# A change to a kernel

A Trainium2 kernel in Tile. Each change is traced through the code before it is run; then its result is given, and at the end why.

## The inputs

From the reference program:

~~~python
kernel_name = 'mk_gnn_preln_d1_gnn_r8_719f78'
~~~

The reference program's inputs, by name, type and shape:

~~~text
x: float32 [12500, 128]
src: int32 [212500]
dst: int32 [212500]
edge_attr_128: float32 [212500, 128]
edge_weight1: float32 [212500, 1]
L0_gnn_Wq: float32 [128, 128]
L0_gnn_bq: float32 [128]
L0_gnn_Wk: float32 [128, 128]
L0_gnn_bk: float32 [128]
L0_gnn_Wv: float32 [128, 128]
L0_gnn_bv: float32 [128]
L0_gnn_Wo: float32 [128, 128]
L0_gnn_bo: float32 [128]
L0_gnn_lam: float32 []
~~~

## The kernel

This version passes the check below. Parts that the changes do not touch are left out, as marked.

~~~python
from contextlib import ExitStack
import concourse.bass as bass
import concourse.tile as tile
from concourse import mybir
from concourse._compat import with_exitstack
F32 = mybir.dt.float32
BF = mybir.dt.bfloat16
I32 = mybir.dt.int32
AF = mybir.ActivationFunctionType
ALU = mybir.AluOpType
AX = mybir.AxisListType
PSUM = bass.MemoryType.PSUM
# ... lines 13 to 18 left out
FAR = 1e30
@with_exitstack
def general_path(ctx: ExitStack, tc: tile.TileContext, x, src, dst, edge_attr,
                              edge_weight, Wq, bq, Wk, bk, Wv, bv, Wo, bo, lam, out):
    nc = tc.nc
    N, F = x.shape
    E = src.shape[0]
    P = 128
# ... lines 27 to 40 left out
    consts = ctx.enter_context(tc.tile_pool(name="consts", bufs=1))
    dram = ctx.enter_context(tc.tile_pool(name="dram", bufs=1, space=DRAM))
    q_table = dram.tile([NH * P, F], F32, name="q_table")
# ... lines 44 to 46 left out
    nc.gpsimd.iota(jp, pattern=[[1, P]], base=0, channel_multiplier=-1)
    ident = consts.tile([P, P], F32, name="ident")
    nc.vector.tensor_scalar(ident, jp, 0.0, None, op0=ALU.is_equal)
# ... lines 50 to 52 left out
    nc.vector.tensor_scalar(ident_hi, ident, float(P), None, op0=ALU.mult)
# ... lines 54 to 58 left out
    nc.gpsimd.iota(slots, pattern=[[1, P]], base=0, channel_multiplier=0,
                   allow_small_or_imprecise_dtypes=True)
# ... lines 61 to 67 left out
    end = consts.tile([P, NH], F32, name="end")
# ... lines 69 to 72 left out
    for lo in range(0, NH, NPART):
        hi = min(lo + NPART, NH - 1)
# ... lines 75 to 89 left out
        for w, to in ((Wq, wqv[:, 0, :]), (Wv, wqv[:, 1, :]), (Wk, wk), (Wo, wo)):
            w_in = wload.tile([P, F], F32, name="w_in")
# ... lines 92 to 99 left out
    src_i = edges.tile([P, J + 1], I32, name="src_i")
    dst_i = edges.tile([P, J + 1], I32, name="dst_i")
    att = edges.tile([P, J + 1], F32, name="att")
    dst_f = edges.tile([P, J + 1], F32, name="dst_f")
    lo_b = edges.tile([P, J + 1], BF, name="lo_b")
    hi_b = edges.tile([P, J + 1], BF, name="hi_b")
    with tc.tile_pool(name="prep", bufs=1) as prep:
        nc.vector.memset(dst_i[:, J:], 0)
        per_edge(dst, dst_i)
        part = prep.tile([P, J + 1], I32, name="part")
# ... lines 110 to 112 left out
        part = prep.tile([P, J + 1], I32, name="part2")
        nc.vector.tensor_single_scalar(part, dst_i, 7, op=ALU.logical_shift_right)
        nc.vector.tensor_copy(hi_b, part)
        per_edge(src, src_i)
        weight = prep.tile([P, J + 1], F32, name="weight")
        nc.vector.memset(weight[:, J:], 1.0)
        per_edge(edge_weight.rearrange("e o -> (e o)"), weight)
        lam_sb = prep.tile([P, 1], F32, name="lam_sb")
        nc.sync.dma_start(lam_sb, lam[None, :].to_broadcast([P, 1]))
        nc.gpsimd.tensor_tensor(att, weight, lam_sb.to_broadcast([P, J + 1]), op=ALU.pow)
        blank = prep.tile([P, C * R], F32, name="blank")
# ... lines 124 to 135 left out
    with tc.tile_pool(name="node", bufs=2) as node, \
# ... lines 137 to 139 left out
        for lo in range(0, NH, NPART):
            mean = node.tile([P, NPART, 2], F32, name="mean")
            inv = node.tile([P, NPART, 1], F32, name="inv")
            for i in range(NPART):
                stats = node.tile([P, 6], F32, name="stats", bufs=4)
# ... lines 145 to 153 left out
                h_ps = node_ps.tile([P, P], F32, name="h_ps")
# ... lines 155 to 172 left out
        upto = hist.tile([P, NH], F32, name="upto", bufs=1)
        nc.vector.tensor_tensor_scan(upto, degree, zeros, 0.0, op0=ALU.add, op1=ALU.add)
        before_ps = hist_ps.tile([P, 1], F32, name="before_ps")
        nc.tensor.matmul(before_ps, later, upto[:, NH - 1:NH], start=True, stop=True)
        before = hist.tile([P, 1], F32, name="before", bufs=1)
        nc.vector.tensor_copy(before, before_ps)
        nc.vector.tensor_scalar(end, upto, before, None, op0=ALU.add)
# ... lines 180 to 192 left out
    with tc.tile_pool(name="work", bufs=3) as work, \
            tc.tile_pool(name="tables", bufs=3) as tables, \
            tc.tile_pool(name="edge_ps", bufs=1, space=PSUM) as edge_ps:
# ... lines 196 to 203 left out
            qq = work.tile([P, B, 2, F], F32, name="qq", bufs=4)
# ... lines 205 to 225 left out
            at = work.tile([P, 2, B], F32, name="at")
# ... lines 227 to 270 left out
    W = 512
    NB = W // P
    lists = ordered.rearrange("(g s e c) r -> s e g (c r)", g=4, s=NS, e=P)
    kept = states.rearrange("(g s e c) r -> s e g c r", g=4, s=NS, e=P)
    with tc.tile_pool(name="scan", bufs=2) as scan, \
            tc.tile_pool(name="scan_ps", bufs=2, space=PSUM) as scan_ps, \
            tc.tile_pool(name="back_ps", bufs=2, space=PSUM) as back_ps:
# ... lines 278 to 283 left out
                weight = scan.tile([P, NB, 4 * R], F32, name="weight")
# ... lines 285 to 308 left out
                far = scan.tile([P, W], F32, name="far")
# ... lines 310 to 314 left out
                keep = scan.tile([P, W], F32, name="keep")
# ... lines 316 to 331 left out
                    t_ps = back_ps.tile([P, NB, 4, R], F32, name="t_ps")
# ... lines 333 to 338 left out
    with tc.tile_pool(name="ends", bufs=1) as ends, \
            tc.tile_pool(name="fin", bufs=2) as fin, \
            tc.tile_pool(name="fin_ps", bufs=2, space=PSUM) as fin_ps:
# ... lines 342 to 344 left out
        some = ends.tile([P, NH], F32, name="some")
        nc.vector.tensor_scalar(some, degree, 0.0, None, op0=ALU.is_gt)
# ... lines 347 to 355 left out
        rows = to_rows(ends, spot, [P, 4, NH], "rows")
        for lo in range(0, NH, NFIN):
            st = fin.tile([P, NFIN, 4, 3 * R], F32, name="st", bufs=3)
# ... lines 359 to 364 left out
            top = fin.tile([P, NFIN, LOG], F32, name="top")
# ... lines 366 to 399 left out
            for i in range(0, NFIN, B):
                nb = min(B, NFIN - i)
                h_ps = fin_ps.tile([P, B, P], F32, name="h_ps")
# ... lines 403 to 415 left out
            hi = min(lo + NFIN, NH - 1)
# ... lines 417 to 420 left out
def ordered_path(ctx: ExitStack, tc: tile.TileContext, flag, x, src, dst, edge_attr, edge_weight,
                 Wq, bq, Wk, bk, Wv, bv, Wo, bo, lam, out):
    nc = tc.nc
    N, F = x.shape
    E = src.shape[0]
    P = 128
    NI = -(-N // P)
    NP = P * NI
    BE, JN = 512, 4
    NB = -(-E // BE)
    S = 5
    T = (NB + S - 1) // S
    G = T - 1
    RB = 4
    RW = NB // RB
    RC = RB * BE
    EL = E - (NB - 1) * BE
    assert S * G + 1 == NB and NB % RB == 0 and EL % JN == 0
    W = 38
    K3 = 3 * W
    H3 = 3 * HEADS
    R = S * H3
    HEAD = 64
    NU, CU = NI // 2, 7
    CH = 2 * CU
    UN = 2 * P
# ... lines 447 to 452 stand in the diff
                and (s == S - 1 or UN * u <= START * (s + 1) + NEAR)]
    def stored_at(u):
        of = parts_of(u)
        t = -(-(UN * (u + 1) + NEAR - START * of[0]) // RATE)
        return t + 2 if len(of) == 1 and t < T else None
    dram = ctx.enter_context(tc.tile_pool(name="dram", bufs=1, space=DRAM))
# ... lines 459 to 464 stand in the diff
    jp = consts.tile([P, P], I32, name="jp")
    nc.gpsimd.iota(jp, pattern=[[1, P]], base=0, channel_multiplier=-1)
    ident = consts.tile([P, P], F32, name="ident")
    nc.vector.tensor_scalar(ident, jp, 0.0, None, op0=ALU.is_equal)
# ... lines 469 to 474 stand in the diff
    before = consts.tile([P, 1], F32, name="before")
    nc.vector.tensor_scalar(before, third, -1.0, None, op0=ALU.mult)
    ones3 = consts.tile([3, P], BF, name="ones3")
    nc.vector.memset(ones3, 1.0)
    eps = consts.tile([P, 1], F32, name="eps")
    nc.vector.memset(eps, EPS)
    wq, wv, wk, wo = [consts.tile([P, F], F32, name=n) for n in ("wq", "wv", "wk", "wo")]
    b3 = consts.tile([3, 3, F], BF, name="b3")
    bv3, bk3, bo3 = [b3[:, i, None, :].to_broadcast([3, JN, F]) for i in range(3)]
    bq_all = consts.tile([P, F], F32, name="bq_all")
# ... lines 485 to 491 stand in the diff
    shows = consts.tile([K4, JN, S, W], BF, name="shows")
# ... lines 493 to 500 stand in the diff
    load = edges.enter_context(tc.tile_pool(name="load", bufs=2))
    pinned = {}
    def pin(inst):
        engine = str(inst.ins.engine)
        if engine in pinned:
            tc.add_manual_dep(inst.ins, pinned[engine], mybir.DependencyInfo(
                mybir.DependencyClass.NoSync, mybir.DependencyReason.DATA), reason="in order")
        pinned[engine] = inst.ins.name
        return inst
    def rows_in(to, t, q):
        top, cut = (RW - 1) * RC, 96
        pin(q.dma_start(to[0:cut, :], t[:cut * RC].rearrange("(r c) -> r c", c=RC)))
        pin(q.dma_start(to[cut:RW - 1, :], t[cut * RC:top].rearrange("(r c) -> r c", c=RC)))
        pin(q.dma_start(to[RW - 1:RW, :E - top], t[None, top:E]))
    qqs, st, eas, behind, base_v, places = {}, {}, {}, {}, {}, {}
    def block_rows(t):
        lo = t if t < G else t - 1
        return lo, slice(0, S * G) if t < G else slice(1, S * G + 1)
    def fetch(t):
        if t >= T:
            return
        far = load.tile([R, BE + 1], BF, name="far", bufs=4)
        lo = t * BE
# ... lines 524 to 530 stand in the diff
        if t >= G:
            return
        at, part = block_rows(t)
        relb = places[t] = load.tile([P, S, BE], BF, name="relb")
        pin(nc.sync.dma_start(relb, rel_d[part].rearrange("(s b) e -> s b e", b=G)
                              [None, :, at, :].to_broadcast([P, S, BE])))
    def fetch_rows(t, of=range(S)):
        if t >= G:
            return
# ... lines 540 to 547 stand in the diff
            pin(nc.sync.dma_start(
                ea, edge_attr[:end * BE, :].rearrange("(s b p j) f -> p s b (j f)", s=S, b=G, p=P)
                [:, :, t, :]))
# ... lines 551 to 561 stand in the diff
                        reason="close behind the products")
            qqs[g] = qq
    few = {}
    def fetch_few():
        few["i"] = consts.tile([EL, 2], I32, name="few_i")
        for i, t in enumerate((src, dst)):
            pin(nc.sync.dma_start(few["i"][:, i:i + 1], t[end * BE:, None]))
    def gather_few():
        rows = gath.tile([P, JN, F], F32, name="qq")[:EL]
        few["q"], few["ea"] = rows[:, 0:2, :], rows[:, 2, :]
        pin(nc.sync.dma_start(few["ea"], edge_attr[end * BE:, :]))
        for i in range(2):
            pin(nc.gpsimd.indirect_dma_start(
                out=few["q"][:, i, :], out_offset=None, in_=q_table,
                in_offset=bass.IndirectOffsetOnAxis(ap=few["i"][:, i:i + 1], axis=0)))
    def units(t, lo, n, c):
        return t[lo * 2 * P:(lo + n) * 2 * P, :].rearrange("(u p k) c -> p u (k c)", p=P, k=2)
    def nodes_in(to, lo, n, q):
        to = to.rearrange("p (u k) f -> p u (k f)", k=2)
        full = min(lo + n, NU - 1) - lo
        if full < n:
            nc.gpsimd.memset(to[96:, full:, :], 0.0)
            pin(q.dma_start(to[:LAST, full, :],
                            x[(NU - 1) * 2 * P:, :].rearrange("(p k) f -> p (k f)", k=2)))
        pin(q.dma_start(to[:, :full, :], units(x, lo, full, F)))
    with tc.tile_pool(name="prep", bufs=1) as prep, \
# ... lines 588 to 691 stand in the diff
            pin(nc.scalar.copy(to, w_ps))
        def turn_ws():
# ... lines 694 to 700 stand in the diff
            pin(nc.vector.tensor_copy(terms[:, 1], rest))
# ... lines 702 to 713 stand in the diff
            pin(nc.vector.tensor_add(sq, stats[:, :, 2], stats[:, :, 5]))
# ... lines 715 to 740 stand in the diff
            n = len(tiles_of(g))
            q_ps = node_ps.tile([P, JN, F], F32, name="q_ps")
# ... lines 743 to 841 stand in the diff
        if u < NU - 1:
            pin(nc.sync.dma_start(to, units(x, u, 1, F)[:, 0, :]))
        else:
            pin(nc.vector.memset(to[96:, :], 0.0))
            pin(nc.sync.dma_start(to[:LAST, :],
                                  x[u * UN:, :].rearrange("(p k) f -> p (k f)", k=2)))
# ... lines 848 to 855 left out
    class Nodes:
# ... lines 857 to 860 left out
        def load_x(self, to=None):
# ... lines 862 to 864 left out
        def load_sums(self, to=None, more=None):
            self.ab = fin.tile([P, JN, 2, 2 * H3], F32, name="ab", bufs=3) if to is None else to
            for i, u in enumerate(self.of):
                both = slice(2 * i, 2 * i + 2)
                of = parts_of(u)
                def rows(s):
# ... lines 871 to 874 left out
        def normalize(self, lo, hi):
            if lo == 0 and self.h is None:
                self.h = fin.tile([P, JN, F], F32, name="h", bufs=4)
            for b in range(lo, min(hi, self.n)):
                n = 2 * self.of[b // 2] + b % 2
                pin(nc.scalar.activation(self.h[:, b, :], self.x[:, b, :], AF.Relu,
                                         bias=shift[:, n:n + 1], scale=inv[:, n:n + 1]))
# ... lines 882 to 928 left out
    rest = [u for _, u in todo] + [u for u in range(NU) if stored_at(u) is None]
    rest = [Nodes(rest[i:i + 2]) for i in range(0, len(rest), 2)]
    with tc.tile_pool(name="work", bufs=2) as work, \
            tc.tile_pool(name="scan", bufs=2) as scan, \
            tc.tile_pool(name="ps", bufs=1, space=PSUM) as ps:
# ... lines 934 to 987 left out
        for i in range(2):
            ends_t.append(scan.tile([K4, P], BF, name=f"ends_t{i + 2}", bufs=1))
            nc.vector.memset(ends_t[-1][0:1, :], 1.0)
        def small(shape, name):
            return ps.tile(shape, F32, name=name, tag="small", bufs=3)
# ... lines 993 to 1024 left out
        def scan_on(t):
# ... lines 1026 to 1028 left out
            pin(nc.vector.tensor_tensor_scan(u[:, :n], d["far"][:, :n], d["l"] if t < G else l_end,
                                             last.get("u", -FAR), op0=ALU.add, op1=ALU.max))
            last["u"] = u[:, BE - 1:]
            if t > 0:
                head = st[t - 1]["head"] = scan.tile([R, HEAD], F32, name="head")
                pin(nc.vector.tensor_tensor_scan(head[:, ::-1], d["far"][:, HEAD:0:-1],
                                                 u[:, HEAD - 1::-1], -FAR, op0=ALU.add, op1=ALU.max))
        def spread_far(t):
            far_ps = st[t]["far_ps"] = small([R, BE], "far_ps")
            pin(nc.scalar.copy(far_ps, st[t]["far"][:, 1:]))
        def scan_back(t):
            d = st[t]
            if t < G:
                m = d["m"] = scan.tile([R, BE], F32, name="m")
                far = d["far"][:, BE:0:-1] if "far_ps" not in d else d["far_ps"][:, ::-1]
                pin(nc.vector.tensor_tensor_scan(m[:, ::-1], far, d["u"][:, ::-1],
                                                 d["head"][:, 0:1], op0=ALU.add, op1=ALU.max))
            else:
# ... lines 1047 to 1052 stand in the diff
            m_ps = d["mT"] = small([P, JN, R], "m_ps")
            for j in range(JN):
                pin(nc.tensor.transpose(m_ps[:n, j, :], d["m"][:, j:width:JN], ident[:R, :R]))
        def powers(t):
            d = st[t]
            back = d["back"] = work.tile([P, JN, S, 2, H3], F32, name="back")
            mT = d["mT"].rearrange("p j (s c) -> p j s c", s=S)
            if t < G:
                e = back[:, :, :, 0, :]
                pin(nc.vector.tensor_sub(e, lTs[t], mT))
                pin(nc.scalar.activation(e, e, AF.Exp, scale=SCALE))
# ... lines 1064 to 1067 left out
        def weigh_powers(t):
            at, part = block_rows(t)
# ... lines 1070 to 1074 left out
        def select(t):
            at, part = block_rows(t)
# ... lines 1077 to 1089 left out
        def to_rows(t):
# ... lines 1091 to 1099 left out
            rows = work.tile([3 * W, 2, 3, 2 * H3], F32, name="rows")
            pin(nc.scalar.copy(rows, w_ps))
            d["rows"] = rows
        def put_rows(t, of=range(S)):
            for i, (lo, own) in enumerate(trios):
                for k in own:
# ... lines 1106 to 1108 left out
                    first = 1 if t == 0 and s > 0 else 0
                    upto = 1 if t == T - 1 and s < S - 1 else W
# ... lines 1111 to 1118 left out
        def nodes_before(t, s):
            new, old = pairs.get(t - t % 2), pairs.get(t - t % 2 - 2)
# ... lines 1121 to 1124 left out
        def nodes_between(t, s):
            new, old = pairs.get(t - t % 2), pairs.get(t - t % 2 - 2)
# ... lines 1127 to 1149 left out
        def halves(n=2):
            return [gath.tile([P, JN, F], F32, name="qq") for _ in range(n)]
        def begin_rest(at):
            if at in turned:
                late.update(zip(turned[at], halves(len(turned[at]))))
            for r, (of, begin) in enumerate(zip(rest, starts)):
                if at == begin:
                    to, of.h = halves()
                    of.load_x(to)
                if at == begin + 2:
                    of.normalize(0, 4)
# ... lines 1161 to 1167 stand in the diff
                        more = gath.tile([P, JN, F], F32, name="qq").rearrange("p j f -> p (j f)")
                        of.more = more[:, :of.n * 4 * H3].rearrange(
                            "p (k i c) -> p k i c", k=of.n, i=2)
                        pin(nc.gpsimd.memset(of.more, 0.0))
        banks = []
        def hold(of, apart=False):
            if apart:
                of.held = ps.tile([P, JN, F], F32, name="eT_ps", bufs=1)
            else:
                of.held = banks.pop(0)
            of.product(of.held, bv3, wv)
# ... lines 1179 to 1193 left out
        for g in range(end):
# ... lines 1195 to 1231 left out
                fetch_rows(ahead, [k])
            later(put_rows, t - 2 if s == 4 else t - 3, [(s + 1) % S])
            if t == G - 1:
                if 0 < s < 4:
                    select(G - 3 + s)
                elif s == 4:
                    for i in (G - 2, G - 1, G):
# ... lines 1239 to 1245 stand in the diff
                    sums[g][of[0] * UN:(of[0] + len(of)) * UN].rearrange(
                        "(n p) i c -> p n (i c)", p=P),
                    blank[:, None, :].to_broadcast([P, 2 * len(of), 2 * 2 * H3])))
        leaving, last_pair = pairs[G - 3], pairs[G - 1]
        leaving.store()
        put_rows(G - 3, range(1, S))
        turn_logits(G - 1)
        last_pair.scores()
        last_pair.turn(small([P, JN, P], "node_ps"))
        scan_on(G - 1)
        hold(rest[0], True)
# ... lines 1257 to 1273 left out
        for r, of in enumerate(rest):
# ... lines 1275 to 1286 left out
        for r, of in enumerate(rest):
            if of.more is not None:
                some = ends_ab[:, r * JN:r * JN + of.n]
# ... lines 1290 to 1292 left out
        for r, of in enumerate(rest):
# ... lines 1294 to 1304 left out
def kernel_body(ctx: ExitStack, tc: tile.TileContext, x, src, dst, edge_attr,
# ... lines 1306 to 1308 left out
    flags = ctx.enter_context(tc.tile_pool(name="flags", bufs=1))
    flag = flags.tile([1, 1], I32, name="flag")
    ordered_path(tc, flag, *given)
    other = nc.values_load(flag[0:1, 0:1], min_val=0, max_val=1)
# ... lines 1313 to 1316 left out
_OUTS = [((12500, 128), 'float32')]
def kernel(**inputs):
# ... lines 1319 to 1325 left out
    for name in _INS:
        a = _np.ascontiguousarray(inputs[name])
        arrays[f"in_{name}_dram"] = a
        args.append(nc.dram_tensor(f"in_{name}_dram", a.shape, _mybir.dt.from_np(a.dtype), kind="ExternalInput").ap())
    for i, (shape, dtype) in enumerate(_OUTS):
        dt = _mybir.dt.from_np(_np.dtype(dtype))
        args.append(nc.dram_tensor(f"out_{i}_dram", shape, dt, kind="ExternalOutput").ap())
# ... lines 1333 to 1335 left out
    got = tuple(r.results[0][f"out_{i}_dram"] for i in range(len(_OUTS)))
    return got[0]
~~~

## The check

Each version is built for the chip and then run in the instruction-level simulator with its race detector on. The run must end, and the outputs must be finite and agree with the reference within bounds. A version can fail by a data race, a semaphore race, a deadlock, NaN or inf, wrong values, a read of memory that it has not written, or a refusal by the build. The simulator fills memory that was never written with NaN and refuses most reads of bytes that still belong to an earlier tile. Tile gives a tile its slot at its first write; tiles of one tag take their slots in the order in which the code first writes them, while other ready work may be reordered; a deadlock over slots is found when the kernel is built.

## Change 1, to the kernel above

~~~diff
--- before.py
+++ after.py
@@ -447,6 +447,7 @@
     LAST = N // 2 - (NU - 1) * P
     assert NI % 2 == 0 and NU % CU == 0 and N % 2 == 0 and 96 <= LAST < P
     START, RATE, NEAR = round(G * BE * N / E), BE * N // E, 90
+    PACE, CLOSE = BE * N / E, 60
     def parts_of(u):
         return [s for s in range(S)
                 if (s == 0 or START * s - NEAR < UN * (u + 1))
@@ -459,6 +460,7 @@
     q_table = dram.tile([NP, F], F32, name="q_table")
     q3_table = dram.tile([3 * NP, F], BF, name="q3_table")
     rel_d = dram.tile([NB, BE], BF, name="rel_d")
+    base_d = dram.tile([NB], I32, name="base_d")
     far_d = dram.tile([NB * BE + JN], BF, name="far_d")
     sums = [dram.tile([NP, 2, 2 * H3], F32, name=f"sums{i}") for i in range(S)]
     consts = ctx.enter_context(tc.tile_pool(name="consts", bufs=1))
@@ -469,6 +471,9 @@
     third = consts.tile([P, 1], F32, name="third")
     threes = consts.tile([P, W], F32, name="threes")
     nc.gpsimd.iota(threes, pattern=[[3, W]], base=0, channel_multiplier=-1,
+                   allow_small_or_imprecise_dtypes=True)
+    blocks = consts.tile([RW, RB], F32, name="blocks")
+    nc.gpsimd.iota(blocks, pattern=[[1, RB]], base=0, channel_multiplier=RB,
                    allow_small_or_imprecise_dtypes=True)
     nc.vector.tensor_scalar(threes, threes, 0.0, None, op0=ALU.is_le)
     nc.vector.tensor_reduce(third, threes, AX.X, ALU.add)
@@ -485,7 +490,6 @@
     inv = consts.tile([P, NI], F32, name="inv")
     shift = consts.tile([P, NI], F32, name="shift")
     blank = jp.bitcast(F32)[:, :2 * 2 * H3]
-    nc.vector.memset(blank, 0.0)
     src_i = consts.tile([P, NB, JN], I32, name="src_i")
     att_t = consts.tile([P, NB, JN], F32, name="att_t")
     K4 = 1 + S * JN
@@ -493,8 +497,12 @@
     ends_t = [consts.tile([K4, P], BF, name=f"ends_t{i}") for i in range(2)]
     for to in ends_t:
         nc.vector.memset(to[0:1, :], 1.0)
-    bases = consts.tile([1, T, S], I32, name="bases")
-    LOOK, QQ = 12, 19
+    bases = consts.tile([1, NB], I32, name="bases")
+    marks = consts.tile([RW, 4, RB], F32, name="marks")
+    worst = consts.tile([RW, 1], F32, name="worst")
+    LEAD, RAW = 3, 13
+    raw_i = consts.tile([P, LEAD, S, JN], I32, name="raw_i")
+    LOOK, QQ, BEGIN = 20, 22, 12
     end = S * G
     edges = ctx.enter_context(ExitStack())
     gath = edges.enter_context(tc.tile_pool(name="gath", bufs=QQ))
@@ -524,7 +532,7 @@
         of = bass.AP(far_d.tensor, far_d.offset + lo, [[G * BE, S], [0, H3], [1, BE + 1]])
         pin(nc.sync.dma_start(far, of))
         _, base_v[t] = nc.values_load_multi_w_load_instructions(
-            bases[0:1, t, 0:S], engines=[mybir.EngineType.SP], min_val=0, max_val=N - 1,
+            bases[0:1, t:t + (S - 1) * G + 1:G], engines=[mybir.EngineType.SP], min_val=0, max_val=N - 1,
             skip_runtime_bounds_check_because="the indices of nodes are below N")
         st[t] = dict(far=far)
     def fetch_places(t):
@@ -540,8 +548,31 @@
         if 0 in of:
             st[t]["win"] = load.tile([K3, S, F], BF, name="win")
         for s in of:
-            pin(nc.sync.dma_start(st[t]["win"][:, s, :],
-                                  q3_table[bass.ds(base_v[t][s] * 3, K3), :]))
+            win = pin(nc.sync.dma_start(st[t]["win"][:, s, :],
+                                        q3_table[bass.ds(base_v[t][s] * 3, K3), :]))
+            apart(win, [term_stores[u] for u in units_of(s, t)])
+    def units_of(s, t):
+        at = PACE * (s * G + t)
+        lo, hi = at - CLOSE, at + CLOSE + W
+        return range(max(0, int(lo // UN)), min(NU - 1, int(hi // UN)) + 1)
+    term_stores = {}
+    def apart(inst, keep=()):
+        tc.declare_no_dep(inst.ins, group="terms", keep=keep,
+                          reason="rows of other nodes, as checked")
+        tc.add_to_no_dep_group("terms", inst.ins)
+    def put_terms(u, q3):
+        put = pin(nc.sync.dma_start(
+            q3_table[3 * u * UN:3 * (u + 1) * UN, :].rearrange("(p k) f -> p (k f)", k=6),
+            q3.rearrange("p k t f -> p (k t f)")))
+        apart(put)
+        term_stores[u] = put.ins
+    due_at = {}
+    for t in range(G):
+        for s in range(S):
+            for u in units_of(s, t):
+                due_at.setdefault(u, t)
+    first_units = [u for u in sorted(due_at, key=lambda u: (due_at[u], u)) if due_at[u] < 5]
+    other_units = [u for u in sorted(due_at, key=lambda u: (due_at[u], u)) if due_at[u] >= 5]
     def fetch_edges(t):
         if t < G:
             ea = eas[t] = load.tile([P, S, JN * F], F32, name="ea")
@@ -551,11 +582,12 @@
     def gather(g):
         if g < end:
             qq = gath.tile([P, JN, F], F32, name="qq")
+            s, t = g % S, g // S
             for j in range(JN):
+                at = raw_i[:, t, s, j:j + 1] if g < RAW else src_i[:, s * G + t, j:j + 1]
                 rows = pin(nc.gpsimd.indirect_dma_start(
-                    out=qq[:, j, :], out_offset=None, in_=q_table,
-                    in_offset=bass.IndirectOffsetOnAxis(
-                        ap=src_i[:, g % S * G + g // S, j:j + 1], axis=0)))
+                    out=qq[:, j, :], out_offset=None, in_=x if g < RAW else q_table,
+                    in_offset=bass.IndirectOffsetOnAxis(ap=at, axis=0)))
                 if (g - LOOK, j) in behind:
                     tc.add_manual_dep(rows.ins, behind[g - LOOK, j], mybir.DependencyInfo(
                         mybir.DependencyClass.Sync, mybir.DependencyReason.SCHED_ONLY),
@@ -588,104 +620,100 @@
             tc.tile_pool(name="node", bufs=2) as node, \
             tc.tile_pool(name="prep_ps", bufs=2, space=PSUM) as prep_ps, \
             tc.tile_pool(name="node_ps", bufs=3, space=PSUM) as node_ps:
-        lam_sb = prep.tile([RW, 1], F32, name="lam_sb")
-        pin(nc.sync.dma_start(lam_sb, lam[None, :].to_broadcast([RW, 1])))
+        raw_r = prep.tile([S, LEAD * BE], I32, name="raw_r", tag="dst")
+        pin(nc.sync.dma_start(raw_r, bass.AP(src.tensor, src.offset, [[G * BE, S], [1, LEAD * BE]])))
         w_in = prep.tile([P, 4, F], F32, name="w_in")
         pin(nc.sync.dma_start(w_in[:, 0, :], Wq))
-        src_r = prep.tile([RW, RC], I32, name="src_r", tag="step")
-        nc.gpsimd.memset(src_r[96:, :], 0)
-        weight = prep.tile([RW, RC], F32, name="weight")
-        nc.gpsimd.memset(weight[96:, :], 1.0)
-        dst_r = prep.tile([RW, RC + 2], I32, name="dst_r")
-        nc.gpsimd.memset(dst_r[96:, :], N)
-        nc.gpsimd.memset(dst_r[:, 0:1], -1)
         xq = prep.tile([P, NI, F], F32, name="xq")
         LOADS = [0, 2, 4] + list(range(CU, NU + 1, CU))
         for lo, hi in zip(LOADS, LOADS[1:]):
             nodes_in(xq[:, 2 * lo:2 * hi, :], lo, hi - lo, nc.sync)
             if lo == 0:
                 pin(nc.sync.dma_start(bq_all, bq[None, :].to_broadcast([P, F])))
-        rows_in(src_r, src, nc.sync)
-        rows_in(weight, edge_weight.rearrange("e o -> (e o)"), nc.sync)
-        rows_in(dst_r[:, 1:RC + 1], dst, nc.sync)
-        pin(nc.gpsimd.dma_start(dst_r[1:, 0:1], dst[RC - 1:(RW - 1) * RC:RC, None]))
-        pin(nc.gpsimd.dma_start(dst_r[:RW - 1, RC + 1:], dst[RC:(RW - 1) * RC + 1:RC, None]))
-        tops = prep.tile([1, T, S], I32, name="tops")
-        heads = prep.tile([1, T, S], I32, name="heads")
-        b_row = prep.tile([1, 3, F], F32, name="b_row")
-        for i, b in enumerate((bv, bk, bo)):
-            pin(nc.sync.dma_start(b_row[:, i, :], b[None, :]))
-        due = prep.tile([1, T, S], F32, name="due")
-        nc.gpsimd.iota(due, pattern=[[RATE, T], [START, S]], base=0, channel_multiplier=0,
-                       allow_small_or_imprecise_dtypes=True)
-        nc.vector.memset(bases, 0)
-        nc.vector.memset(tops, 0)
-        nc.vector.memset(heads, N)
-        for s in range(S):
-            at = s * G * BE
-            pin(nc.sync.dma_start(bases[:, :, s:s + 1], dst[None, at:at + G * BE + 1:BE, None]))
-            n = min(T, (E - at - HEAD) // BE + 1)
-            pin(nc.sync.dma_start(heads[:, :n, s:s + 1],
-                                  dst[None, at + HEAD - 1:at + (n - 1) * BE + HEAD:BE, None]))
-            n = min(T, (E - at) // BE)
-            pin(nc.sync.dma_start(tops[:, :n, s:s + 1],
-                                  dst[None, at + BE - 1:at + (n - 1) * BE + BE:BE, None]))
-        pin(nc.sync.dma_start(tops[:, T - 1:, S - 1:S], dst[None, E - 1:E, None]))
-        for i, w in enumerate((Wv, Wk, Wo)):
-            pin(nc.gpsimd.dma_start(w_in[:, i + 1, :], w))
-        lam_v = nc.values_load(lam_sb[0:1, 0:1].bitcast(I32))
-        with tc.If(lam_v != 0x3F800000):
-            nc.gpsimd.tensor_tensor(weight, weight, lam_sb.to_broadcast([RW, RC]), op=ALU.pow)
         def show():
             of = prep.tile([K4, JN, S, W], F32, name="of_f", tag="of", bufs=2)
             nc.gpsimd.iota(of, pattern=[[1, JN], [JN, S], [0, W]], base=1, channel_multiplier=-1,
                            allow_small_or_imprecise_dtypes=True)
+            row = prep.tile([1, JN, S, W], F32, name="of_row", tag="of", bufs=2)
+            nc.gpsimd.iota(row, pattern=[[0, JN], [0, S], [1, W]], base=1, channel_multiplier=0,
+                           allow_small_or_imprecise_dtypes=True)
             nc.vector.tensor_scalar(shows, of, 0.0, -1.0, op0=ALU.is_equal, op1=ALU.mult)
-            nc.gpsimd.iota(of[0:1], pattern=[[0, JN], [0, S], [1, W]], base=1, channel_multiplier=0,
-                           allow_small_or_imprecise_dtypes=True)
-            nc.vector.tensor_copy(shows[0:1], of[0:1])
+            nc.vector.tensor_copy(shows[0:1], row)
         show()
+        def raw_indices():
+            of = prep.tile([S, LEAD, P, JN], F32, name="raw_f", tag="weight")
+            for t in range(LEAD):
+                pin(nc.vector.tensor_copy(
+                    of[:, t], raw_r.rearrange("s (t p j) -> s t p j", t=LEAD, j=JN)[:, t]))
+                t_ps = prep_ps.tile([P, JN, S], F32, name="t_ps")
+                for j in range(JN):
+                    pin(nc.tensor.transpose(t_ps[:, j, :], of[:, t, :, j], ident[:S, :S]))
+                pin(nc.vector.tensor_copy(raw_i[:, t], t_ps.rearrange("p j s -> p s j")))
+        raw_indices()
+        for g in range(RAW):
+            gather(g)
+        src_r = prep.tile([RW, RC], I32, name="src_r")
+        weight = prep.tile([RW, RC], F32, name="weight", tag="weight")
+        dst_r = prep.tile([RW, RC + 1], I32, name="dst_r", tag="dst")
+        rest = E - (RW - 1) * RC
+        pin(nc.vector.memset(src_r[96:, rest:], 0))
+        pin(nc.vector.memset(weight[96:, rest:], 1.0))
+        pin(nc.vector.memset(dst_r[96:, 1 + rest:], N))
+        pin(nc.vector.memset(dst_r[:, 0:1], -1))
+        nc.vector.memset(blank, 0.0)
+        rows_in(src_r, src, nc.sync)
+        for i, w in enumerate((Wv, Wk, Wo)):
+            pin(nc.sync.dma_start(w_in[:, i + 1, :], w))
+        rows_in(dst_r[:, 1:], dst, nc.sync)
+        pin(nc.sync.dma_start(dst_r[1:, 0:1], dst[RC - 1:(RW - 1) * RC:RC, None]))
+        rows_in(weight, edge_weight.rearrange("e o -> (e o)"), nc.sync)
+        lam_sb = prep.tile([RW, 1], F32, name="lam_sb")
+        pin(nc.sync.dma_start(lam_sb, lam[None, :].to_broadcast([RW, 1])))
+        b_row = prep.tile([1, 3, F], F32, name="b_row")
+        for i, b in enumerate((bv, bk, bo)):
+            pin(nc.sync.dma_start(b_row[:, i, :], b[None, :]))
+        def powers_of_weights():
+            lam_v = nc.values_load(lam_sb[0:1, 0:1].bitcast(I32))
+            with tc.If(lam_v != 0x3F800000):
+                nc.gpsimd.tensor_tensor(weight, weight, lam_sb.to_broadcast([RW, RC]), op=ALU.pow)
         def turn_edges(of, to, which=range(RB)):
             cols = of.rearrange("r (a p j) -> r a j p", a=RB, j=JN)
             for a in which:
                 t_ps = prep_ps.tile([P, JN, RW], F32, name="t_ps")
                 for j in range(JN):
                     pin(nc.tensor.transpose(t_ps[:, j, :], cols[:, a, j, :], ident[:RW, :RW]))
-                pin(nc.vector.tensor_copy(to[:, a:NB:RB, :], t_ps.rearrange("p j r -> p r j")))
-        dst_f = dst_r.bitcast(F32)
+                pin(nc.scalar.copy(to[:, a:NB:RB, :], t_ps.rearrange("p j r -> p r j")))
         src_f = src_r.bitcast(F32)
-        rel = dst_f[:, 1:RC + 1]
-        got = {}
         def of_tile():
             return prep.tile([P, RC], BF, name="of", bufs=2)[:RW]
         def edges_0():
-            pin(nc.gpsimd.tensor_copy(src_f, src_r))
-            pin(nc.gpsimd.tensor_copy(dst_f, dst_r))
+            pin(nc.vector.tensor_copy(src_f, src_r))
         def edges_1():
             turn_edges(src_f, src_i)
-            step = got["step"] = prep.tile([RW, RC + 1], F32, name="step", tag="step")
-            pin(nc.gpsimd.tensor_sub(step, dst_f[:, 1:], dst_f[:, :RC + 1]))
         def edges_2():
             turn_edges(weight, att_t)
         def edges_3():
-            of = got["cuts"] = of_tile()
-            pin(nc.gpsimd.tensor_scalar(of, got["step"][:, :RC], 0.0, -FAR, op0=ALU.is_gt, op1=ALU.mult))
-            base_c = prep.tile([RW, RB], F32, name="base_c")
-            pin(nc.vector.tensor_copy(base_c, dst_f[:, 1:RC + 1:BE]))
+            for i, lo in enumerate((1, BE, HEAD, 0)):
+                pin(nc.vector.tensor_copy(marks[:, i], dst_r[:, lo:lo + (RB - 1) * BE + 1:BE]))
+            pin(nc.sync.dma_start(base_d.rearrange("(r a) -> r a", a=RB),
+                                  dst_r[:, 1:RC + 1:BE]))
+            rel_b = of_tile().rearrange("r (a e) -> r a e", a=RB)
             for a in range(RB):
-                part = rel[:, a * BE:(a + 1) * BE]
-                pin(nc.vector.tensor_scalar(part, part, base_c[:, a:a + 1], 1.0, op0=ALU.subtract,
-                                            op1=ALU.add))
-            rel_b = got["rel_b"] = of_tile().rearrange("r (a e) -> r a e", a=RB)
-            pin(nc.gpsimd.tensor_copy(rel_b.rearrange("r a (j p) -> r a j p", j=JN),
-                                      rel.rearrange("r (a p j) -> r a j p", a=RB, j=JN)))
+                pin(nc.vector.tensor_scalar(
+                    rel_b[:, a].rearrange("r (j p) -> r p j", j=JN),
+                    dst_r[:, 1 + a * BE:1 + (a + 1) * BE].rearrange("r (p j) -> r p j", j=JN),
+                    marks[:, 0, a:a + 1], 1.0, op0=ALU.subtract, op1=ALU.add))
+            pin(nc.sync.dma_start(rel_d.rearrange("(r a) e -> r a e", a=RB), rel_b))
+            pin(nc.sync.dma_start(bases, base_d[None, :]))
         def edges_4():
-            pin(nc.sync.dma_start(far_d[:NB * BE].rearrange("(r c) -> r c", c=RC), got["cuts"]))
-            pin(nc.sync.dma_start(far_d[None, NB * BE:], got["cuts"][0:1, 0:JN]))
-            pin(nc.sync.dma_start(rel_d.rearrange("(r a) e -> r a e", a=RB), got["rel_b"]))
-        def edges_5():
-            bad = got["bad"] = prep.tile([RW, 1], F32, name="bad")
-            pin(nc.vector.tensor_reduce(bad, got["step"][:, :RC], AX.X, ALU.min))
+            cuts = of_tile()
+            pin(nc.vector.tensor_tensor(cuts, dst_r[:, 1:], dst_r[:, :RC], op=ALU.is_gt))
+            far_b = of_tile()
+            pin(nc.scalar.mul(far_b, cuts, -FAR))
+            pin(nc.sync.dma_start(far_d[:NB * BE].rearrange("(r c) -> r c", c=RC), far_b))
+            pin(nc.sync.dma_start(far_d[None, NB * BE:], far_b[0:1, 0:JN]))
+            pin(nc.vector.scalar_tensor_tensor(cuts, dst_r[:, 1:], 0.0, dst_r[:, :RC], op0=ALU.add,
+                                               op1=ALU.is_lt, accum_out=worst))
         def turn_w(i, to):
             w_ps = prep_ps.tile([P, F], F32, name="t_ps")
             pin(nc.tensor.transpose(w_ps, w_in[:, i, :], ident))
@@ -694,7 +722,7 @@
             for i, to in ((1, wv), (2, wk), (3, wo)):
                 turn_w(i, to)
         def biases():
-            terms = prep.tile([1, 3, 3, F], BF, name="terms", tag="terms")
+            terms = prep.tile([1, 3, 3, F], BF, name="terms")
             rest = prep.tile([1, 3, F], F32, name="rest")
             pin(nc.vector.tensor_copy(terms[:, 0], b_row))
             pin(nc.vector.tensor_sub(rest, b_row, terms[:, 0]))
@@ -702,12 +730,26 @@
             pin(nc.vector.tensor_sub(terms[:, 2], rest, terms[:, 1]))
             for i in range(3):
                 pin(nc.sync.dma_start(b3[i:i + 1], terms[:, i]))
-        def statistics(lo, hi):
+        GN = -(-NI // JN)
+        NT = NI + RAW * JN
+        invs = prep.tile([P, RAW * JN], F32, name="invs")
+        shifts = prep.tile([P, RAW * JN], F32, name="shifts")
+        def tile_at(i):
+            return xq[:, i, :] if i < NI else qqs[(i - NI) // JN][:, (i - NI) % JN, :]
+        def columns(of, more, lo, hi):
+            return of[:, lo:hi] if lo < NI else more[:, lo - NI:hi - NI]
+        def count(i):
+            batch = batches[0]
+            lo, hi = batch
+            if i == lo:
+                made["stats"] = node.tile([P, CH, 6], F32, name="stats", bufs=2)
+            pin(nc.vector.bn_stats(made["stats"][:, i - lo, :], tile_at(i)))
+            if i < hi - 1:
+                return
+            batches.pop(0)
             n = hi - lo
-            stats = node.tile([P, CH, 6], F32, name="stats", bufs=1)[:, :n]
-            for i in range(n):
-                pin(nc.vector.bn_stats(stats[:, i, :], xq[:, lo + i, :]))
-            sums3 = node.tile([P, 3, CH], F32, name="sums3", bufs=4)[:, :, :n]
+            stats = made["stats"][:, :n]
+            sums3 = node.tile([P, 3, CH], F32, name="sums3", bufs=2)[:, :, :n]
             total, apart, sq = sums3[:, 0], sums3[:, 1], sums3[:, 2]
             pin(nc.vector.tensor_add(total, stats[:, :, 1], stats[:, :, 4]))
             pin(nc.vector.tensor_sub(apart, stats[:, :, 1], stats[:, :, 4]))
@@ -715,26 +757,26 @@
             pin(nc.vector.scalar_tensor_tensor(apart, apart, F / 4.0, apart, op0=ALU.mult,
                                                op1=ALU.mult))
             pin(nc.vector.tensor_add(sq, sq, apart))
-            return lo, hi, total, sq
-        def scale(lo, hi, total, sq):
-            of = inv[:, lo:hi]
+            of = columns(inv, invs, lo, hi)
             pin(nc.scalar.activation(of, sq, AF.Sqrt, bias=eps, scale=1.0 / F))
             pin(nc.vector.reciprocal(of, of))
-            pin(nc.vector.scalar_tensor_tensor(shift[:, lo:hi], total, -0.5, of, op0=ALU.mult,
-                                               op1=ALU.mult))
-        GN = -(-NI // JN)
+            pin(nc.vector.scalar_tensor_tensor(columns(shift, shifts, lo, hi), total, -0.5, of,
+                                               op0=ALU.mult, op1=ALU.mult))
         hTs = {}
         def tiles_of(g):
+            if g >= GN:
+                return range(NI + (g - GN) * JN, NI + (g - GN + 1) * JN)
             return range(g * JN, min(NI, (g + 1) * JN))
         def rectify(g):
             for i in tiles_of(g):
-                pin(nc.scalar.activation(xq[:, i, :], xq[:, i, :], AF.Relu, bias=shift[:, i:i + 1],
-                                         scale=inv[:, i:i + 1]))
+                pin(nc.scalar.activation(tile_at(i), tile_at(i), AF.Relu,
+                                         bias=columns(shift, shifts, i, i + 1),
+                                         scale=columns(inv, invs, i, i + 1)))
         def turn_h(g):
             n = len(tiles_of(g))
             h_ps = node_ps.tile([P, JN, P], F32, name="h_ps")
             for b, i in enumerate(tiles_of(g)):
-                pin(nc.tensor.transpose(h_ps[:, b, :], xq[:, i, :], ident))
+                pin(nc.tensor.transpose(h_ps[:, b, :], tile_at(i), ident))
             hT = hTs[g] = node.tile([P, JN, P], F32, name="hT", bufs=2)
             pin(nc.scalar.copy(hT[:, :n], h_ps[:, :n]))
         def nodes_q(g):
@@ -743,99 +785,67 @@
             for b in range(n):
                 pin(nc.tensor.matmul(q_ps[:, b, :], hTs[g][:, b, :], wq, start=(b == 0),
                                      stop=(b == n - 1)))
-            q = xq[:, g * JN:g * JN + n, :]
+            q = xq[:, g * JN:g * JN + n, :] if g < GN else qqs[g - GN]
             pin(nc.vector.tensor_add(q, q_ps[:, :n], bq_all[:, None, :].to_broadcast([P, n, F])))
-            pin(nc.sync.dma_start(units(q_table, g * 2, n // 2, F),
-                                  q.rearrange("p (u k) f -> p u (k f)", k=2)))
+            if g < GN:
+                pin(nc.sync.dma_start(units(q_table, g * 2, n // 2, F),
+                                      q.rearrange("p (u k) f -> p u (k f)", k=2)))
             del hTs[g]
         q3s = {}
-        def terms_q(g):
-            if g < GN:
-                n = len(tiles_of(g))
-                q = xq[:, g * JN:g * JN + n, :]
-                q3 = node.tile([P, JN, 3, F], BF, name="q3", bufs=4)
-                q3 = q3s[g] = q3[:, :n]
+        def terms_of(u, half):
+            q = xq[:, 2 * u:2 * u + 2, :]
+            if half == 0:
+                q3 = q3s[u] = node.tile([P, 2, 3, F], BF, name="q3", bufs=3)
                 pin(nc.scalar.copy(q3[:, :, 0, :], q))
                 pin(nc.vector.tensor_sub(q, q, q3[:, :, 0, :]))
-            if g > 0:
-                n = len(tiles_of(g - 1))
-                q = xq[:, (g - 1) * JN:(g - 1) * JN + n, :]
-                q3 = q3s.pop(g - 1)
+            else:
+                q3 = q3s.pop(u)
                 pin(nc.scalar.copy(q3[:, :, 1, :], q))
                 pin(nc.vector.tensor_sub(q3[:, :, 2, :], q, q3[:, :, 1, :]))
-                lo = (g - 1) * JN * P
-                pin(nc.sync.dma_start(
-                    q3_table[3 * lo:3 * (lo + n * P), :].rearrange("(u p k) f -> p u (k f)", p=P, k=6),
-                    q3.rearrange("p (u k) t f -> p u (k t f)", k=2)))
-        side = {0: edges_0, 4: turn_ws, 6: biases, 9: edges_1, 15: edges_2, 18: edges_3}
+                put_terms(u, q3)
+        side = {3: turn_ws, 8: biases, 9: edges_0, 12: edges_1, 19: powers_of_weights}
         turn_w(0, wq)
-        parts = [(2 * lo, 2 * hi) for lo, hi in zip(LOADS, LOADS[1:])]
-        measured = []
-        def measure(upto):
-            while parts and parts[0][0] < (upto + 1) * JN:
-                measured.append(statistics(*parts.pop(0)))
-        def ready(upto):
-            while measured and measured[0][0] < (upto + 1) * JN:
-                scale(*measured.pop(0))
-        measure(1)
-        ready(1)
-        for g in range(-2, GN):
-            if g + 2 < GN:
+        made = {}
+        bounds = [0, 4, 8] + list(range(20, NI, 12)) + [NI] + list(range(NI + 8, NT, 8)) + [NT]
+        batches = list(zip(bounds, bounds[1:]))
+        counted = [0]
+        def count_upto(upto):
+            while counted[0] < min(upto, NT):
+                count(counted[0])
+                counted[0] += 1
+        count_upto(8)
+        new = list(first_units)
+        for g in range(-2, GN + RAW):
+            if g + 2 < GN + RAW:
                 rectify(g + 2)
-            if 0 <= g + 1 < GN:
+            if 0 <= g + 1 < GN + RAW:
                 turn_h(g + 1)
             if g >= 0:
                 nodes_q(g)
-            ready(g + 4)
-            measure(g + 6 + min(max(g, 0), 6))
+            count_upto(4 * (g + 7))
             if g in side:
                 side[g]()
-            if g == 9:
+            if g == 10:
                 fetch_edges(0)
                 fetch_few()
-        for g in range(LOOK):
-            gather(g)
-        gather_few()
-        edges_4()
-        for g in range(GN + 1):
-            terms_q(g)
-            if g == 3:
+            r = g - GN
+            if r == -1:
+                for b in range(RAW, LOOK):
+                    gather(b)
+                gather_few()
+                edges_3()
+            if r >= 0 and r < len(new):
+                terms_of(new[r], 0)
+            if 0 < r <= len(new):
+                terms_of(new[r - 1], 1)
+            if r == 3:
+                fetch_places(0)
+            if r == 4:
+                edges_4()
                 fetch(0)
-                fetch_places(0)
-            if g == 2:
-                edges_5()
-        bad = got["bad"]
-        found = prep.tile([1, 8], F32, name="found")
-        bad_ps = prep_ps.tile([1, P], F32, name="t_ps")
-        pin(nc.tensor.transpose(bad_ps[:, :RW], bad, ident[:RW, :RW]))
-        nc.vector.tensor_reduce(found[:, 0:1], bad_ps[:, :RW], AX.X, ALU.min)
-        nc.vector.tensor_scalar(found[:, 0:1], found[:, 0:1], 0.0, None, op0=ALU.is_lt)
-        base_f = prep.tile([1, T, S], F32, name="base_f", tag="terms")
-        pin(nc.vector.tensor_copy(base_f, bases))
-        top_f = tops.bitcast(F32)
-        pin(nc.vector.tensor_copy(top_f, tops))
-        head_f = heads.bitcast(F32)
-        pin(nc.vector.tensor_copy(head_f, heads))
-        nc.vector.tensor_sub(head_f[:, 1:], head_f[:, 1:], top_f[:, :T - 1])
-        nc.vector.tensor_reduce(found[:, 6:7], head_f[:, 1:].rearrange("o t s -> o (t s)"), AX.X, ALU.min)
-        nc.vector.tensor_scalar(found[:, 6:7], found[:, 6:7], 0.5, None, op0=ALU.is_lt)
-        nc.vector.tensor_sub(top_f, top_f, base_f)
-        nc.vector.tensor_reduce(found[:, 1:2], top_f.rearrange("o t s -> o (t s)"), AX.X, ALU.max)
-        nc.vector.tensor_scalar(found[:, 1:2], found[:, 1:2], float(W) - 0.5, None, op0=ALU.is_gt)
-        halo = prep.tile([1, 8], F32, name="halo")
-        nc.vector.tensor_tensor(halo[:, 1:S], base_f[:, 0, 1:S], base_f[:, 1, 1:S], op=ALU.is_equal)
-        nc.vector.tensor_reduce(found[:, 2:3], halo[:, 1:S], AX.X, ALU.max)
-        nc.vector.tensor_sub(halo[:, 0:S - 2], base_f[:, 1, 2:S], base_f[:, 0, 1:S - 1])
-        nc.vector.tensor_scalar(halo[:, 0:S - 2], halo[:, 0:S - 2], float(W) - 0.5, None, op0=ALU.is_lt)
-        nc.vector.tensor_reduce(found[:, 3:4], halo[:, 0:S - 2], AX.X, ALU.max)
-        far = top_f
-        nc.vector.tensor_sub(far, base_f, due)
-        nc.vector.tensor_reduce(found[:, 4:5], far, AX.XY, ALU.min)
-        nc.vector.tensor_scalar(found[:, 4:5], found[:, 4:5], -float(NEAR), None, op0=ALU.is_lt)
-        nc.vector.tensor_reduce(found[:, 5:6], far[:, 0:2], AX.XY, ALU.max)
-        nc.vector.tensor_scalar(found[:, 5:6], found[:, 5:6], float(NEAR), None, op0=ALU.is_gt)
-        nc.vector.tensor_reduce(found[:, 7:8], found[:, 0:7], AX.X, ALU.max)
-        nc.vector.tensor_copy(flag, found[:, 7:8])
+            if r == 6:
+                edges_2()
+        assert len(new) < RAW
     fin = ctx.enter_context(tc.tile_pool(name="fin", bufs=2))
     def unit_in(to, u):
         to = to.rearrange("p k f -> p (k f)")
@@ -1047,6 +1057,59 @@
                 head = st[t - 1]["head"]
                 m = d["m"] = scan.tile([R, HEAD], F32, name="m_end", bufs=1)
                 pin(nc.vector.tensor_sub(m, head, l_end))
+        held = {}
+        def other_terms(t, s):
+            if s == 0 and other_units and due_at[other_units[0]] <= t + 5:
+                held["u"] = other_units.pop(0)
+            if not held:
+                return
+            u = held["u"]
+            if s == 0:
+                held["q"] = work.tile([P, 2, F], F32, name="more_q", bufs=1)
+                pin(nc.sync.dma_start(held["q"].rearrange("p k f -> p (k f)"),
+                                      units(q_table, u, 1, F)[:, 0, :]))
+            elif s == 2:
+                q3 = held["q3"] = work.tile([P, 2, 3, F], BF, name="more_q3", bufs=1)
+                pin(nc.scalar.copy(q3[:, :, 0, :], held["q"]))
+                pin(nc.vector.tensor_sub(held["q"], held["q"], q3[:, :, 0, :]))
+            elif s == 3:
+                pin(nc.scalar.copy(held["q3"][:, :, 1, :], held["q"]))
+                pin(nc.vector.tensor_sub(held["q3"][:, :, 2, :], held["q"], held["q3"][:, :, 1, :]))
+                put_terms(u, held["q3"])
+                held.clear()
+        def examine():
+            n = 5
+            seen = scan.tile([RW, n, RB], F32, name="seen", bufs=1)
+            base, top, first, prev = [marks[:, i] for i in range(4)]
+            pin(nc.vector.tensor_sub(seen[:, 0], top, base))
+            pin(nc.vector.tensor_scalar(seen[:, 0], seen[:, 0], float(W) - 0.5, None, op0=ALU.is_gt))
+            pin(nc.vector.tensor_sub(seen[:, 1], first, prev))
+            pin(nc.vector.tensor_scalar(seen[:, 1], seen[:, 1], 0.5, None, op0=ALU.is_lt))
+            pin(nc.vector.scalar_tensor_tensor(seen[:, 4], blocks, -PACE, base, op0=ALU.mult,
+                                               op1=ALU.add))
+            pin(nc.vector.tensor_scalar(seen[:, 2], seen[:, 4], CLOSE - 1.0, None, op0=ALU.is_gt))
+            pin(nc.vector.tensor_scalar(seen[:, 3], seen[:, 4], 1.0 - CLOSE, None, op0=ALU.is_lt))
+            pin(nc.vector.tensor_scalar(seen[:, 4], worst.to_broadcast([RW, RB]), 0.5, None,
+                                        op0=ALU.is_gt))
+            some = scan.tile([RW, 1], F32, name="some", bufs=1)
+            pin(nc.vector.tensor_reduce(some, seen.rearrange("r i a -> r (i a)"), AX.X, ALU.max))
+            some_ps = small([1, RW], "some_ps")
+            pin(nc.tensor.transpose(some_ps, some, ident[:RW, :RW]))
+            found = scan.tile([1, 8], F32, name="found", bufs=1)
+            pin(nc.vector.tensor_reduce(found[:, 0:1], some_ps, AX.X, ALU.max))
+            halo = scan.tile([1, 2, S], F32, name="halo", bufs=1)
+            edge = scan.tile([1, 2, S], F32, name="edge", bufs=1)
+            for i in range(2):
+                pin(nc.vector.tensor_copy(edge[:, i], bases[:, i:i + (S - 1) * G + 1:G]))
+            pin(nc.vector.tensor_tensor(halo[:, 0, 1:S], edge[:, 0, 1:S], edge[:, 1, 1:S],
+                                        op=ALU.is_equal))
+            pin(nc.vector.tensor_reduce(found[:, 1:2], halo[:, 0, 1:S], AX.X, ALU.max))
+            pin(nc.vector.tensor_sub(halo[:, 1, 0:S - 2], edge[:, 1, 2:S], edge[:, 0, 1:S - 1]))
+            pin(nc.vector.tensor_scalar(halo[:, 1, 0:S - 2], halo[:, 1, 0:S - 2], float(W) - 0.5, None,
+                                        op0=ALU.is_lt))
+            pin(nc.vector.tensor_reduce(found[:, 2:3], halo[:, 1, 0:S - 2], AX.X, ALU.max))
+            pin(nc.vector.tensor_reduce(found[:, 3:4], found[:, 0:3], AX.X, ALU.max))
+            pin(nc.vector.tensor_copy(flag, found[:, 3:4]))
         def turn_max(t):
             d = st[t]
             n, width = (P, BE) if t < G else (HEAD // JN, HEAD)
@@ -1161,7 +1224,7 @@
                 if at == begin + 3:
                     of.hT = late[r]
                     of.turn(small([P, JN, P], "node_ps"))
-            if at == LOOK - 1:
+            if at == BEGIN - 1:
                 for of in rest:
                     of.more = None
                     if any(len(parts_of(u)) > 1 for u in of.of):
@@ -1239,7 +1302,10 @@
                         show_ends(i)
             behind[g + 1, 3] = pinned[products]
             nodes_between(t, s)
-            begin_rest(g - (end - LOOK))
+            other_terms(t, s)
+            if g == 12 * S:
+                examine()
+            begin_rest(g - (end - BEGIN))
             if g < S:
                 of = [u for u in range(NU) if g in parts_of(u)]
                 pin(nc.scalar.dma_start(
~~~

### Trace

1. The hunks in order.
 - `PACE`, `CLOSE`: new host constants.
 - `base_d`: new DRAM tile. `blocks`: new iota tile.
 - `blank`'s memset moves later. `bases` becomes `[1, NB]`. `marks`, `worst`, `raw_i` are new; `LOOK` 12→20, `QQ` 19→22, `BEGIN` = 12.
 - `fetch` indexes `bases` with stride `G`. `fetch_rows` puts its reads of `q3_table` in a no-dependency group with kept stores. `units_of`, `put_terms`, `due_at` are new.
 - `gather` takes its first 13 groups from `x` through `raw_i`.
 - Prep: tags `dst`, `weight`, `of` are shared differently; edges 0, 1, 3 and 4 are rewritten; statistics run in batches over 150 tiles; only some units of `q3_table` are written here.
 - Main loop: `other_terms`, `examine` (one "small" PSUM tile), `begin_rest` measured from `BEGIN`.

2. Sizes. N = 12500 gives NI = 98, NU = 49, NP = 12544. The asserts and `W = 38` fit E = 212500: NB = 416 = 5·83+1, NB % 4 = 0, EL = 20. The input list, with `E = src.shape[0]`, gives this E. Then T = 84, G = 83, RW = 104, RC = 2048, PACE = 30.12. `rest = 212500 - 103*2048` = 1556.

3. `bases[0:1, t:t + (S - 1) * G + 1:G]`: t = 0 gives 0, 83, …, 332; t = 83 gives 83 … 415, and the slice ends at 416. It is in bounds. The bytes come from `dst_r[:, 1:RC + 1:BE]` through `base_d`, all 416 entries, before `fetch(0)` at r = 4. Block b is row b//4, column b%4, so the flat order matches.

4. Do the raw indices reach the right edges? `raw_r[s, t*512 + p*4 + j]` is the edge of block s·83+t. The transpose of `of[:, t, :, j]` gives `[P, S]`, and the copy stores `raw_i[:, t, s, j]`. Group g uses t = g//5, s = g%5; g = 12 gives t = 2 < LEAD. The largest source index is 4·42496+1535, inside E. PSUM is written by PE and read by VectorE, and the fp32 integers are exact.

5. Slots. `raw_r` and `dst_r` share "dst", bufs 1; `raw_f` and `weight` share "weight". The memsets of the new tiles are pinned on VectorE after the copies, and the PE transposes they wait for are issued earlier and need nothing later, so no cycle forms. "of" has two slots: `of`, `row`, then `rel_b`, `cuts`, `far_b`. `far_b` waits for the store of `rel_b`, which is already in the sync order ahead of the far stores. That closes.

6. Is every byte of `dst_r` written? Column 0 gets -1, then rows 1.. by DMA. Rows 0–102 are loaded in full, row 103 to 1556, and the memset from partition 96 covers the tail with N. `src_r` and `weight` follow the same pattern. Start partition 96 for eight rows is a quadrant start.

7. Statistics run before `rectify`? Bounds are 0, 4, 8, 20, 32, …, 92, 98, 106, …, 146, 150. The largest batch is 12, under CH = 14. `count_upto(8)` precedes `rectify(0)`. At trip g, 4g+24 tiles have been counted; with batches of 12, at least 4g+13 are closed, and `rectify(g + 2)` needs up to 4g+11. At g+2 = 25 the tiles are 98–101 while 116 are counted, so batch 98–106 is closed. The end is capped by `NT`. `qqs` entries 0–12 exist because `gather(g)` ran first. A batch never straddles 98, so `columns` picks one tile.

8. The raw groups become q in place: relu on ScalarE, transpose, matmul, then `tensor_add` into `qqs[g - GN]`. Groups 25–37 map to 0–12. `if g < GN` keeps them from being stored in `q_table`. Groups 13–19 and the few rows gather `q_table` after the store of group 24 at r = -1. The values match a gather of finished rows.

9. Edge values. `rel_b[:, a]` seen as "(j p) -> p j" receives `dst - base + 1` from "(p j)", the same permutation as the removed copy. `cuts` is 1 where dst rises, and times -FAR gives the old far. `cuts` is then rewritten after ScalarE reads it, an ordinary WAR. `worst` counts descents; an ordered list gives 0. `marks` columns 1, 512, 64, 0 are first, last, 64th and previous; 512+3·512 = 2048 is the last column. Pads of N leave the last block's spread small.

10. `term_stores[u]` must exist when `fetch_rows` reads it, else Python raises. By hand at t = 0: s0 → 0; s1 at 2499.7, lo 9.53, hi 10.15 → 9, 10; s2 → 19; s3 → 29; s4 → 38, 39. By t < 5 also 20 (t = 1) and 30 (t = 3). That is 9 units, `assert len(new) < RAW` holds, and r = 9 finishes them.

11. The other 40 units fall due at 5, 6, 8, 10, 12, 14, 14, 16, …, 73. One is popped per t when due ≤ t+5. The worst pairs, such as 14 and 14, are popped at t = 9 and 10, stored at s = 3 of t = 10, four blocks early. Due 5 is stored in t = 0. The value of `ahead` is left out. `win` has two buffers of `load`, which makes a lead beyond about two blocks useless, so the stores are traced first unless the lead is four or more.

12. Does removing dependencies open a race? `keep` holds stores over at-60 … at+98. The window is base … base+37, so the kept units cover it while base stays within 60 of PACE·block. For random sorted destinations with about 223 edges of deviation over 17 per node, the deviation is about 13 nodes, so 59 is about 4.5 times that. Each unit is stored once, from disjoint rows, so store–store and read–later-store pairs do not overlap. A DMA that reads what an earlier DMA wrote needs a semaphore wait even on one queue, as the Trainium skill states under "Two DMAs through the same engine are not ordered"; `keep` retains that wait.

13. Layout of `put_terms`: row 3(256u+2p+k)+t holds `q3[p, k, t]`, matching k = 6 rows per partition. `other_terms` reloads q from `q_table` by the same `units` map, then splits at s = 2 and 3. `held.clear()` comes before the next s = 0.

14. `gath`: 20 groups plus few is 21 of 22, and later gathers reuse slots behind the products. At `end - 12` about 12 are live and 10 are free, against 7 before, so `halves` has room. Whether unseen lines derive `starts` from `LOOK` cannot be told.

15. `examine` writes all five `seen` planes before the reduce, `found` 0–2 before 3, and reads only written parts of `halo`. `some_ps` is a PE transpose into one "small" bank, read by VectorE at once. Could three small tiles be held at g = 60 by readers pinned after it? The surrounding allocations are left out, so the question stays open.

16. `powers_of_weights` at g = 19 writes `weight` on GpSimd before `edges_2` at g = 31 reads it. `nc.scalar.copy` into int32 `src_i` is a PSUM read with an SBUF write, legal for ScalarE. `blank` is cleared after `ident` has read `jp`.

17. Space. In the main phase `gath` grows 6144 bytes, `more_q` 1024, `more_q3` 1536, and small tiles a few hundred. In prep, `q3` falls from 12288 to 4608 and three tiles of 1680 go, so that phase does not grow. The main total cannot be formed.

18. Weighing. No certain fault was found. The riskiest new access is the undeclared read of `q3_table` beside later stores; `apart(win, [term_stores[u] for u in units_of(s, t)])` closes it, with windows inside the kept units. What remains is space in the main phase, the small slot in `examine` and the unseen lead of `fetch_rows`. The forecast is a pass.

Verdict before the run: it passes the check (chance of passing: 72 in 100).

### Result

The version passed the check.

## Why change 1 passed

A near version read memory that it had not written, or went out of bounds:

~~~text
RuntimeError: Attempt to read data for sbuf tensor shift_98 (id: 22) accessed memory that's uninitialized
~~~

From that version to this one:

~~~diff
--- before.py
+++ after.py
@@ -823,5 +823,5 @@
             if g >= 0:
                 nodes_q(g)
-            count_upto(8 + 4 * (g + 3))
+            count_upto(4 * (g + 7))
             if g in side:
                 side[g]()
~~~

The most fragile place is the distance between counting and use. `count(i)` writes `inv` and `shift` only when a batch closes (`if i < hi - 1: return`), and the batches from tile 8 to tile 92 hold 12 tiles each: `bounds` runs 0, 4, 8, 20, 32 and so on. Each trip calls `rectify(g + 2)` before its own `count_upto`, so it relies on the previous trip.

With `count_upto(4 * (g + 7))`, trip g = -1 counts to 24. Trip 0 then rectifies tiles 8 to 11, whose batch closed at 20. At every later 12-tile batch, the first group starts at 4g+8, the batch closes at 4g+20, and 4g+24 tiles are counted. The margin is four tiles. The raw tiles start at 4g+6 in batches of at most 8, so 4g+14 suffices.

The near version had `count_upto(8 + 4 * (g + 3))`, which is 4g+20. After g = -1 it had counted 16 tiles, so batch 8 to 20 was open when `rectify(2)` traced `bias=columns(shift, shifts, i, i + 1)`. No write to those columns stood before the read, hence the message on `shift_98`. Tile 8 is the likely first reader; the message names only the tensor.

The deciding rule comes from the code and the message: Tile orders a read behind writes already traced, and the simulator refuses most reads of bytes never written, an activation's `bias` here.

On a chip. No chip run of this version is shown, and a pass in the simulator leaves that open.

The trace in hindsight. Step 7 decided it: it checked closed batches against `rectify(g + 2)`, exactly where the near version broke. The final weighing named the `q3_table` reads as riskiest instead; the passing run includes them, but no run shown leaves out the kept stores.

One false statement, in step 7: "At trip g, 4g+24 tiles have been counted". At g = -2 that gives 16, but only `count_upto(8)` has run, so 8 are counted. Tiles 0 to 3 are closed, so the conclusion stands.

Steps 11, 14, 15 and 17 left open the value of `ahead`, `starts`, the small slot in `examine` and the main-phase space; the pass settles these for the build and the simulator. Step 12's estimate of the spread of destinations is settled only for the inputs run.

To carry over. When per-tile results are written only as a batch closes, check at the first use of each batch that the previous trip's count reaches that batch's end, not merely the tile being read, and do the first trips by hand.
